# A change to a kernel

A Trainium2 kernel in raw Bass. Each change is traced through the code before it is run; then its result is given, and at the end why.

## The inputs

From the reference program:

~~~python
kernel_name = 'mk_seq_preln_d2_jaxref_r4_a28b4e'
~~~

The reference program's inputs, by name, type and shape:

~~~text
L0_attn_x: float32 [8, 512, 256]
L0_attn_Wqkv: float32 [768, 256]
L0_attn_bqkv: float32 [768]
L0_attn_Wproj: float32 [256, 256]
L0_attn_bproj: float32 [256]
L0_ffn_gate_w: float32 [256, 8]
L0_ffn_w1: float32 [8, 256, 1024]
L0_ffn_b1: float32 [8, 1024]
L0_ffn_w2: float32 [8, 1024, 256]
L0_ffn_b2: float32 [8, 256]
L1_attn_W_Q: float32 [16, 256, 1]
L1_attn_W_K: float32 [16, 256, 1]
L1_attn_W_V: float32 [16, 256, 64]
L1_attn_W_O: float32 [256, 64, 16]
L1_attn_ln1_w: float32 [256]
L1_attn_ln1_b: float32 [256]
L1_attn_ln2_w: float32 [256]
L1_attn_ln2_b: float32 [256]
L1_attn_W1: float32 [256, 1024]
L1_attn_b1: float32 [1024]
L1_attn_W2: float32 [1024, 256]
L1_attn_b2: float32 [256]
L1_ffn_router_w: float32 [256, 64]
L1_ffn_router_b: float32 [64]
L1_ffn_w1: float32 [64, 256, 64]
L1_ffn_b1: float32 [64, 64]
L1_ffn_w2: float32 [64, 64, 256]
L1_ffn_b2: float32 [64, 256]
L1_ffn_sw1: float32 [2, 256, 512]
L1_ffn_sb1: float32 [2, 512]
L1_ffn_sw2: float32 [2, 512, 256]
L1_ffn_sb2: float32 [2, 256]
~~~

## The kernel

This version passes the check below. Parts that the changes do not touch are left out, as marked.

~~~python
from contextlib import ExitStack
import numpy as np
import concourse.bass as bass
from concourse import mybir
F32 = mybir.dt.float32
F32R = mybir.dt.float32r
BF16 = mybir.dt.bfloat16
I32 = mybir.dt.int32
U32 = mybir.dt.uint32
ALU = mybir.AluOpType
ACT = mybir.ActivationFunctionType
AX = mybir.AxisListType
P = 128
B, S, D = 8, 512, 256
TOKENS = B * S
NT = TOKENS // P
TB = S // P
KC = D // P
# ... lines 19 to 25 left out
        self.sem = ctx.enter_context(nc.semaphore(name))
        self.name, self.per_turn, self.base, self.n = name, per_turn, base, 0
    def tick(self, amount=1):
        self.n += amount
        return amount
    def at(self, count, turn=None):
        return (0 if turn is None else turn * self.per_turn) + (self.base + count)
# ... lines 33 to 53 left out
        def sb(name, shape, dt=F32):
            return ctx.enter_context(nc.sbuf_tensor("a0_" + name, shape, dt))
        def ps(name, shape=(P, 512), dt=F32):
            return ctx.enter_context(nc.psum_tensor("a0_" + name, list(shape), dt))
        def sig(name, per_turn=0):
            return Signal(ctx, nc, "a0_" + name, per_turn)
# ... lines 60 to 70 left out
        stats, mv = sb("stats", [P, NT, 6]), sb("mv", [P, NT, 2])
        var, rstd, newton, half, ones = (sb(n_, [P, NT]) for n_ in ("var", "rstd", "newton", "half", "ones"))
# ... lines 73 to 75 left out
        turned = sb("turned", [P, 2, H0, DH0])
# ... lines 77 to 96 left out
        ring = [ps(f"ring{k}", (P, 2 * S)) for k in range(3)]
# ... lines 98 to 125 left out
        loaded, w_split = sig("loaded"), sig("w_split")
        stat_step, refined = sig("stat_step"), sig("refined")
# ... lines 128 to 143 left out
        def turns(engine, prepare, body, finish):
            prepare()
            body(0, 0, False, True)
            with engine.Fori(0, (B - 2) // 2) as i:
                body(i * 2 + 1, 1, True, True)
                body(i * 2 + 2, 0, True, True)
            body(B - 1, 1, True, False)
            finish()
# ... lines 152 to 193 left out
                    sp.dma_start(const_raw[rows, 0, u, :], t["ident"][cut, :]).then_inc(loaded.sem, loaded.tick(16))
# ... lines 195 to 218 left out
            def body(s, m, before, more):
                if more:
                    add_bias(s + 1)
                    stack(s + 1, 1 - m, range(TB))
                    turn_step.close()
# ... lines 224 to 546 left out
def route0_phase(nc, g, t):
    with ExitStack() as ctx:
        def sb(name, shape, dt=F32):
            return ctx.enter_context(nc.sbuf_tensor("r0_" + name, shape, dt))
        def sig(name, per_turn=0, base=0):
            return Signal(ctx, nc, "r0_" + name, per_turn, base)
        gate_raw = sb("gate_raw", [P, KC, E0])
        gate_hi, gate_lo = sb("gate_hi", [P, KC, E0], F32R), sb("gate_lo", [P, KC, E0], F32R)
        tri_raw, tri, ones = sb("tri_raw", [P, P]), sb("tri", [P, P], BF16), sb("ones", [P, P], BF16)
        expert_ids, slot_ids = sb("expert_ids", [P, NT, E0]), sb("slot_ids", [1, MAPPED, E0])
        stats, mv = sb("stats", [P, NT, 6]), sb("mv", [P, NT, 2])
# ... lines 558 to 566 left out
        first = sb("first", [P, NT])
        both = [sb(f"both{k}", [P, NT, E0], BF16) for k in range(3)]
# ... lines 569 to 571 left out
        row_f, over = sb("row_f", [P, NT]), sb("over", [1, MAPPED])
# ... lines 573 to 576 left out
        loaded, split = sig("loaded"), sig("split")
        mean_var, rstd_ready, stat_step = sig("mean_var"), sig("rstd_ready"), sig("stat_step")
# ... lines 579 to 581 left out
        route_step, picked, ranked, rows_ready = sig("route_step"), sig("picked"), sig("ranked"), sig("rows_ready")
# ... lines 583 to 793 left out
def experts0_phase(nc, g, t):
    with ExitStack() as ctx:
        def sb(name, shape, dt=F32):
            return ctx.enter_context(nc.sbuf_tensor("e0_" + name, shape, dt))
        def sig(name, per_turn=0, base=0):
            return Signal(ctx, nc, "e0_" + name, per_turn, base)
        w1, w2 = sb("w1", [P, KC, F0]), sb("w2", [P, FC0, D])
        w1_parts = [[sb(f"w1_{part}{k}", [P, KC, F0], F32R) for part in ("hi", "lo")] for k in range(2)]
        w2_parts = [[sb(f"w2_{part}{k}", [P, FC0, D], F32R) for part in ("hi", "lo")] for k in range(2)]
        b1, b2 = [sb(f"b1_{k}", [P, FC0]) for k in range(2)], [sb(f"b2_{k}", [P, D]) for k in range(2)]
# ... lines 804 to 809 left out
        h_ps = ctx.enter_context(nc.psum_tensor("e0_h_ps", [P, FC0 * SLOT_TOKENS], F32))
# ... lines 811 to 926 left out
        def _(act):
# ... lines 928 to 931 left out
            with act.Fori(0, TURNS) as i:
                for k in range(2):
                    act.wait_ge(rest_loaded[k].sem, rest_loaded[k].at(48 * k, i))
                    for b in range(BANKS):
                        act.wait_ge(h_done.sem, h_done.at(k * BANKS + b + 1, i))
                        act.wait_ge(h_lo.sem, h_lo.at((k - 1) * BANKS + b + 1, i))
                        for f in range(PER_BANK * b, PER_BANK * (b + 1)):
                            at = f * SLOT_TOKENS
                            act.activation(h[:, f, :], h_ps[:, at:at + SLOT_TOKENS], ACT.Gelu,
                                           bias=b1[k][:, f:f + 1]).then_inc(h_ready.sem, h_ready.tick())
# ... lines 942 to 986 left out
HC = HD1 // P
F1 = 1024
FC1 = F1 // P
COS_EPS = 1e-6
def attention1_phase(nc, g, t):
    with ExitStack() as ctx:
        def sb(name, shape, dt=F32):
            return ctx.enter_context(nc.sbuf_tensor("a1_" + name, shape, dt))
        def ps(name):
            return ctx.enter_context(nc.psum_tensor("a1_" + name, [P, S], F32))
        def sig(name, per_turn=0, base=0):
            return Signal(ctx, nc, "a1_" + name, per_turn, base)
        QUAD = 32
        ROWS = QUAD + H1
        parts = lambda name, shape: [sb(f"{name}_{part}", shape, F32R) for part in ("hi", "lo")]
        wqk, wv, wo = parts("wqk", [P, KC, 2, ROWS]), parts("wv", [P, KC, HD1]), parts("wo", [P, HC, D])
        w1, w2 = parts("w1", [P, KC, F1]), parts("w2", [P, FC1, D])
        scale1, shift1, scale2, shift2 = (sb(n_, [P, KC]) for n_ in ("scale1", "shift1", "scale2", "shift2"))
# ... lines 1005 to 1011 stand in the diff
        nothing, two_rows = sb("nothing", [P, P], F32R), sb("two_rows", [P, P], F32R)
        b2_raw, b2_rows = sb("b2_raw", [1, D]), sb("b2_rows", [P, 2, D], F32R)
        stats, mv = sb("stats", [P, NT, 6]), sb("mv", [P, NT, 2])
# ... lines 1015 to 1020 left out
        zn = sb("zn", [P, TB, D])
        yT = sb("yT", [P, KC, S])
        front_T = [parts(f"frontT{m}", [P, KC, S]) for m in range(2)]
        back_T = parts("backT", [P, KC, S])
# ... lines 1025 to 1036 stand in the diff
        loaded, piece_hi, split = sig("loaded"), sig("piece_hi"), sig("split")
        staged = [sig(f"staged{k}") for k in range(3)]
# ... lines 1039 to 1047 stand in the diff
                3), sig("refined2", 12)
        x_plus = sig("x_plus", TB)
        znB, trB, yB_full, yB_hi, yB_lo = sig("znB", TB), sig("trB", KC), sig("yB_full", KC), sig("yB_hi", KC), sig("yB_lo", KC)
        up_done, hid_ready, hid_hi, hid_lo, down_done = (sig(n_, FC1) for n_ in ("up_done", "hid_ready", "hid_hi", "hid_lo",
                "down_done"))
        added = sig("added", TB, 1)
        block = ctx.enter_context(nc.Block())
# ... lines 1055 to 1072 stand in the diff
                (scale1[:, :], t["ln1_w"][:, :]), (shift1[:, :], t["ln1_b"][:, :]),
                (scale2[:, :], t["ln2_w"][:, :]), (shift2[:, :], t["ln2_b"][:, :]),
                (b1[:, :], t["b1_1"][:, :]), (b2_raw[:, :], t["b2_1"].unsqueeze(0)),
                (both[:, :], t["both"][:, :]), (phase[:, :], t["phase"][:, :]),
            ):
                sp.dma_start(dst, src).then_inc(loaded.sem, loaded.tick(16))
# ... lines 1079 to 1083 left out
            def store_rows(s, m):
                sp.wait_ge(rows_ready.sem, rows_ready.at(1, s))
                for j in range(2):
                    rows = slice(j * QUAD, j * QUAD + H1)
                    sp.dma_start(rows_store[m, j], trig[rows, 1, :]).then_inc(rows_stored.sem, rows_stored.tick(16))
                    sp.dma_start(rows_store[m, 2 + j], den[rows, :]).then_inc(rows_stored.sem, rows_stored.tick(16))
                sp.wait_ge(rows_stored.sem, rows_stored.at(64, s))
            def spread_rows(s, m, c):
                k = c % RINGS
                for e in range(2):
                    row = rows_store[m, :, 2 * c + e, :].unsqueeze(0).broadcast_to([DH1, 4, S])
                    sp.dma_start(spread[k][e * DH1:(e + 1) * DH1, :, :], row).then_inc(spread_landed[k].sem, 16)
            def store_tokens(s):
# ... lines 1097 to 1123 stand in the diff
                if n >= RING:
                    pool.wait_ge(combined.sem, combined.at(2 * (n - RING + 1)))
                for k in range(2):
                    pool.indirect_dma_start(
                        out=got(n, k), out_offset=None, in_=t["sorted_y"][:, :],
                        in_offset=bass.IndirectOffsetOnAxis(ap=g.row[k][:, n:n + 1],
# ... lines 1130 to 1132 left out
            def refine(s):
                pool.wait_ge(seeded2.sem, seeded2.at(3, s))
                refined2.n = 0
                rsqrt_refine(pool, refined2, s, rstd2[:, :], half2[:, :], newton2[:, :], three_halves[:, 0, 0:TB])
            def residual(s):
                for n in range(TB):
# ... lines 1139 to 1172 stand in the diff
            dve.memset(b2_rows[:, :, :].bitcast(F32), 0.0).then_inc(stat_step.sem, stat_step.tick())
            dve.memset(two_rows[:, :].bitcast(F32), 0.0).then_inc(stat_step.sem, stat_step.tick())
            dve.wait_ge(stat_step.sem, stat_step.at(stat_step.n))
            for k in range(2):
                dve.memset(two_rows[k * QUAD:k * QUAD + 1, :].bitcast(F32), 1.0).then_inc(stat_step.sem, stat_step.tick())
            def low_weights(pieces):
                for m in pieces:
                    _, _, c, n = BIG[m]
                    dve.wait_ge(piece_hi.sem, piece_hi.at(m + 1))
                    dve.tensor_tensor(part_of(m, 1), raw(m, c, n), part_of(m, 0), ALU.subtract).then_inc(split.sem, split.tick())
# ... lines 1183 to 1205 left out
            for k in range(2):
                dve.tensor_tensor(b2_rows[QUAD:QUAD + 1, k, :], b2_raw[:, :], b2_rows[0:1, 0, :],
                                  ALU.subtract).then_inc(stat_step.sem, stat_step.tick())
            dve.wait_ge(stat_step.sem, stat_step.at(stat_step.n))
            dve.wait_ge(refined.sem, refined.at(12))
            dve.tensor_tensor(minus[:, :], mv[:, :, 0], rstd[:, :], ALU.mult).then_inc(stat_step.sem, stat_step.tick())
            dve.wait_ge(stat_step.sem, stat_step.at(stat_step.n))
            dve.tensor_scalar(minus[:, :], minus[:, :], -1.0, None, ALU.mult).then_inc(stat_step.sem, stat_step.tick())
            dve.wait_ge(stat_step.sem, stat_step.at(stat_step.n))
            token = lambda ap, s, n: ap[:, bass.ds(s * TB + n, 1)]
# ... lines 1216 to 1222 stand in the diff
                    c = int(at[3])
                    dve.wait_ge(yF_hi.sem, yF_hi.at(c + 1, s))
                    dve.tensor_tensor(front_T[m][1][:, c, :], yT[:, c, :], front_T[m][0][:, c, :],
                                      ALU.subtract).then_inc(yF_lo.sem, yF_lo.tick())
                if at == "keys":
                    dve.wait_ge(trig_ready.sem, trig_ready.at(1, s))
                    dve.tensor_tensor_scan(run[0:ROWS, :], ones[0:ROWS, :].broadcast_to([ROWS, S]), trig[:, 1, :], 0.0,
                                           ALU.mult, ALU.add).then_inc(front_step.sem, front_step.tick())
                    dve.wait_ge(front_step.sem, front_step.at(1, s))
# ... lines 1232 to 1243 stand in the diff
                    back_step.n = seeded2.n = 0
                    dve.wait_ge(wo_done.sem, wo_done.at(HC, s))
                    for n in range(TB):
                        dve.scalar_tensor_tensor(out=mixed[:, n, :], in0=g.x[:, s * TB + n, :], scalar=token(rstd, s, n),
                                                 in1=tile_of(wo_ps, n),
                                                 op0=ALU.mult, op1=ALU.add).then_inc(mixed_ready.sem, mixed_ready.tick())
                    for n in range(TB):
                        dve.wait_ge(mixed_ready.sem, mixed_ready.at(n + 1, s))
# ... lines 1252 to 1266 left out
                if at == "low":
                    for c in range(KC):
                        dve.wait_ge(yB_hi.sem, yB_hi.at(c + 1, s))
                        dve.tensor_tensor(back_T[1][:, c, :], yT[:, c, :], back_T[0][:, c, :],
                                          ALU.subtract).then_inc(yB_lo.sem, yB_lo.tick())
                if at == "add":
                    dve.wait_ge(down_done.sem, down_done.at(FC1, s))
                    dve.wait_ge(x_plus.sem, x_plus.at(TB, s))
                    for n in range(TB):
# ... lines 1276 to 1320 stand in the diff
                act.wait_ge(staged[m % 3].sem, staged[m % 3].at(16 * (m // 3 + 1)))
                act.activation(part_of(m, 0), raw(m, c, n), ACT.Copy).then_inc(piece_hi.sem, piece_hi.tick())
            act.wait_ge(split.sem, split.at(len(BIG)))
            def channels(s, c, ps_, done, full, high, dst, scale, shift):
                act.wait_ge(done.sem, done.at(c + 1, s))
                act.activation(yT[:, c, :], ps_[:, :], ACT.Identity, bias=shift[:, c:c + 1],
                               scale=scale[:, c:c + 1]).then_inc(full.sem, full.tick())
                act.wait_ge(full.sem, full.at(c + 1, s))
# ... lines 1329 to 1389 stand in the diff
            TERMS = ((0, 0), (0, 1), (1, 0))
            def product(out, pairs):
                ops = [(l[a], r[b]) for l, r in pairs for a, b in TERMS]
                for m, (l, r) in enumerate(ops):
                    last = pe.matmul(out, l, r, start=(m == 0), stop=(m == len(ops) - 1))
                return last
            def tiles_product(banks, left, right, c, chunks, opening):
                for bank in banks if c == 0 else ():
                    pe.matmul(bank[:, :], opening[:, :], b2_rows[:, :, :].rearrange("p k d -> p (k d)"), start=True, stop=False)
                for n in range(TB):
                    for m, (a, b) in enumerate(TERMS):
# ... lines 1401 to 1494 stand in the diff
CH = ROUTED + SHARED
FAR = -3.0e38
def experts1_phase(nc, g, t, out):
    with ExitStack() as ctx:
        def sb(name, shape, dt=F32):
            return ctx.enter_context(nc.sbuf_tensor("e1_" + name, shape, dt))
        def ps(name):
            return ctx.enter_context(nc.psum_tensor("e1_" + name, [P, 512], F32))
        def sig(name, per_turn=0, base=0):
            return Signal(ctx, nc, "e1_" + name, per_turn, base)
        parts = lambda name, shape: [sb(f"{name}_{part}", shape, F32R) for part in ("hi", "lo")]
        w1, w2 = parts("w1", [P, KC, CH * P]), parts("w2", [P, CH, D])
        BIASES = E1 + 2
        b2 = sb("b2", [P, D])
        b1 = sb("b1", [P, CH])
        router, router_b = sb("router", [P, KC, E1]), sb("router_b", [P, E1])
        SPREADS = 3
        spread = [sb(f"spread{k}", [P, S]) for k in range(SPREADS)]
        top8 = sb("top8", [P, TB, TOPK1])
        stats, mv = top8[:, :, 0:6], sb("mv", [P, TB, 2])
# ... lines 1515 to 1525 left out
        share_store = nc.dram_tensor("share_store", [E1, S], F32, kind="Internal").ap()
# ... lines 1527 to 1529 left out
        h_ps = [ps("h0_ps"), ps("h1_ps")]
# ... lines 1531 to 1541 left out
        spread_landed = [sig(f"spread_landed{k}", 32 * len(range(k, ROUTED, SPREADS))) for k in range(SPREADS)]
        y_hi, y_lo = sig("y_hi", KC), sig("y_lo", KC)
        up_done, h_ready = sig("up_done", CH), sig("h_ready", CH)
        scaled = sig("scaled", ROUTED)
        h_hi, h_lo, down_done = sig("h_hi", CH), sig("h_lo", CH), sig("down_done", CH - 1)
        y_done, added = sig("y_done", TB), sig("added", TB, 1)
# ... lines 1548 to 1550 left out
        STAGES = [stage_buf[:, :], x_res[:, :, :].rearrange("p a b -> p (a b)")]
        flat = lambda tile: tile[:, :, :].rearrange("p a b -> p (a b)")
        PIECES = []
# ... lines 1554 to 1562 left out
        def turns(engine, prepare, body):
            prepare(0, None)
            body(0, True, True)
            with engine.Fori(0, B - 2) as i:
                body(i + 1, True, False)
            body(B - 1, False, False)
# ... lines 1569 to 1631 left out
            def refine(i):
                pool.wait_ge(prep.sem, prep.at(SEEDED, i))
                refined.n = 0
                rsqrt_refine(pool, refined, i, rstd[:, :], half[:, :], newton[:, :], g.three_halves[:, :])
            def body(i, more, first):
                if more:
                    refine(i + 1)
# ... lines 1639 to 1814 left out
                def up(c):
                    if first and c % 8 == 0:
                        pe.wait_ge(w_ready.sem, w_ready.at(AHEAD + GROUP * (c // 8) + 2))
                    if c >= 2:
                        pe.wait_ge(h_ready.sem, h_ready.at(c - 1, i))
                    ops = [(w1[a][:, k, c * P:(c + 1) * P], yT[b][:, k, :]) for k in range(KC) for a, b in TERMS]
                    for m, (l, r) in enumerate(ops):
                        last = pe.matmul(h_ps[c % 2][:, :], l, r, start=(m == 0), stop=(m == len(ops) - 1))
                    last.then_inc(up_done.sem, up_done.tick())
# ... lines 1824 to 1854 left out
        g.ident = ctx.enter_context(nc.sbuf_tensor("ident_f32", [P, P], F32))
        g.three_halves = ctx.enter_context(nc.sbuf_tensor("three_halves", [P, TB], F32))
        g.scratch = ctx.enter_context(nc.sbuf_tensor("scratch", [P, 16], F32))
        t["x3"] = nc.dram_tensor("x3", [B, P, TB, D], F32, kind="Internal").ap()
# ... lines 1859 to 1881 left out
    angles = (pos[:, None] / np.float32(10000.0) ** (np.arange(0, DH0, 2,
                                                               dtype=np.float32) / np.float32(DH0))).astype(np.float32)
# ... lines 1884 to 1903 left out
    out["both"] = np.tile(np.eye(32, 48, dtype=np.float32) + np.eye(32, 48, 32, dtype=np.float32), (4, 1))
# ... lines 1905 to 1931 left out
    for name, value in layouts({k: _np.asarray(v_) for k, v_ in inputs.items()}).items():
# ... lines 1933 to 1937 left out
~~~

## The check

Each version is built for the chip and then run in the instruction-level simulator with its race detector on. The run must end, and the outputs must be finite and agree with the reference within bounds. A version can fail by a data race, a semaphore race, a deadlock, NaN or inf, wrong values, a read of memory that it has not written, or a refusal by the build. The simulator fills memory that was never written with NaN and refuses most reads of bytes that still belong to an earlier tile.

## Change 1, to the kernel above

~~~diff
--- before.py
+++ after.py
@@ -1005,7 +1005,7 @@
         b1 = sb("b1", [P, FC1])
         phase = sb("phase", [P, 1])
         both = sb("both", [P, ROWS])
-        ones, carrier = sb("ones", [P, 1]), sb("carrier", [P, 1])
+        ones, floor = sb("ones", [P, 1]), sb("floor", [P, 1])
         RINGS = 2
         spread = [sb(f"spread{k}", [P, 4, S]) for k in range(RINGS)]
         rows_store = nc.dram_tensor("rows_store", [2, 4, H1, S], F32, kind="Internal").ap()
@@ -1025,12 +1025,13 @@
         trig = sb("trig", [ROWS, 2, S])
         run, den = sb("run", [P, S]), sb("den", [ROWS, S])
         values_heads, running_hidden = sb("values_heads", [P, 4, S]), sb("running_hidden", [P, 4, S])
-        values, heads = ([values_heads[:, k + m, :] for m in range(2)] for k in (0, 2))
-        running, hidden = ([running_hidden[:, k + m, :] for m in range(2)] for k in (0, 2))
+        heads = [values_heads[:, 2 + m, :] for m in range(2)]
+        zf = values_heads[:, 0:2, :].rearrange("p a (b d) -> p (a b) d", d=D)
+        hidden = [running_hidden[:, 2 + m, :] for m in range(2)]
         weighted = sb("weighted", [P, 2, 2, S])
         head_parts = sb("head_parts", [P, 2, 2, S], F32R)
         hidden_parts = sb("hidden_parts", [P, 2, 2, S], F32R)
-        v_ps, f_ps, h_ps = [ps("v0_ps"), ps("v1_ps")], ps("f_ps"), ps("h_ps")
+        v_ps, run_ps, h_ps = [ps("v0_ps"), ps("v1_ps")], ps("run_ps"), ps("h_ps")
         wo_ps = [ps("wo0_ps"), ps("wo1_ps")]
         out_ps = [ps("out0_ps"), ps("out1_ps")]
         tile_of = lambda banks, n: banks[n // 2][:, (n % 2) * D:(n % 2 + 1) * D]
@@ -1039,9 +1040,10 @@
         stat_step, seeded, refined = sig("stat_step"), sig("seeded"), sig("refined")
         znF, trF, yF_full, yF_hi, yF_lo = sig("znF", TB), sig("trF", KC), sig("yF_full", KC), sig("yF_hi", KC), sig("yF_lo", KC)
         angles, tanhs, trig_ready = sig("angles", 2), sig("tanhs", 2), sig("trig_ready", 1)
-        front_step, den_in, den_done, rows_ready = sig("front_step", 3), sig("den_in", 1), sig("den_done", 1), sig("rows_ready", 1)
+        front_step, den_in, den_done, den_taken, rows_ready = sig("front_step", 2), sig("den_in", 1), sig("den_done", 1), sig(
+                "den_taken", 1), sig("rows_ready", 1)
         rows_stored, spread_landed = sig("rows_stored", 64), [sig(f"spread_landed{k}", 16 * HC) for k in range(RINGS)]
-        v_done, v_taken = sig("v_done", HC), sig("v_taken", HC)
+        v_done = sig("v_done", HC)
         weighted_ready, scanned, turned = sig("weighted_ready", 2 * HC), sig("scanned", 2 * HC), sig("turned", 2 * HC)
         heads_ready, heads_hi, heads_lo, wo_done = (sig(n_, HC) for n_ in ("heads_ready", "heads_hi", "heads_lo", "wo_done"))
         mixed_ready, back_step, seeded2, refined2 = sig("mixed_ready", TB), sig("back_step", 2 * TB + 2), sig("seeded2",
@@ -1055,18 +1057,15 @@
         RING = TB
         got = lambda n, k: (zn, mixed)[k][:, n % RING, :]
         gathered, combined = [sig(f"gathered{m}") for m in range(RING)], sig("combined")
-        UPS = {2: (0,), 3: (1,), 4: (2, 3), 5: (4,), 6: (5, 6), 7: (7,)}
         RAW = [weighted[:, :, :, :].rearrange("p a b s -> p (a b s)")] + [tile[:, :,
                                                                                :].rearrange("p a s -> p (a s)") for tile in (values_heads, running_hidden)]
         raw = lambda m, c, n: RAW[m % 3][:, 0:c * n].rearrange("p (c n) -> p c n", c=c)
         BIG = ((wqk, "wqk", KC, 2 * ROWS), (wv, "wv", KC, HD1), (wo, "wo", HC, D),
                (w1, "w1_1", KC, F1), (w2, "w2_1", FC1, D))
         part_of = lambda m, k: BIG[m][0][k][:, :, :, :].rearrange("p c q r -> p c (q r)") if BIG[m][0] is wqk else BIG[m][0][k][:, :, :]
-        def turns(engine, front, body, tail):
-            front()
-            for s in range(B):
-                body(s, s % 2, s > 0, s < B - 1)
-            tail()
+        CHUNKS, BACK = B * HC, HC + 4
+        STAGES = CHUNKS + BACK + 2
+        live = lambda s: 0 <= s < B
         @block.sync
         def _(sp):
             for dst, src in (
@@ -1097,27 +1096,21 @@
                 sp.wait_ge(added.sem, added.at(TB, s))
                 sp.dma_start(t["x3"][s:s + 1, :, :, :].rearrange("o p n d -> p (o n) d"),
                              g.x[:, s * TB:(s + 1) * TB, :]).then_inc(loaded.sem, loaded.tick(16))
-            def first():
-                store_rows(0, 0)
-                for c in range(RINGS):
-                    spread_rows(0, 0, c)
-            def body(s, m, more_back, more_front):
-                for c in range(HC):
-                    if c == 2 and s >= 2:
-                        store_tokens(s - 2)
-                    if c + RINGS == HC and more_front:
-                        store_rows(s + 1, 1 - m)
-                    if c + RINGS < HC or more_front:
-                        sp.wait_ge(turned.sem, turned.at(2 * (c + 1), s))
-                    if c + RINGS < HC:
-                        spread_rows(s, m, c + RINGS)
-                    elif more_front:
-                        spread_rows(s + 1, 1 - m, c + RINGS - HC)
-            def tail():
-                for s in (B - 2, B - 1):
-                    store_tokens(s)
-                sp.wait_ge(loaded.sem, loaded.at(loaded.n))
-            turns(sp, first, body, tail)
+            store_rows(0, 0)
+            for c in range(RINGS):
+                spread_rows(0, 0, c)
+            for n in range(STAGES):
+                s, c = n // HC, n % HC
+                if c == 6 and live(s + 1):
+                    store_rows(s + 1, (s + 1) % 2)
+                if n + RINGS < CHUNKS:
+                    ahead = n + RINGS
+                    sp.wait_ge(turned.sem, turned.at(2 * (n + 1)))
+                    spread_rows(ahead // HC, ahead // HC % 2, ahead % HC)
+                if c == 5 and live(s - 2):
+                    store_tokens(s - 2)
+            store_tokens(B - 1)
+            sp.wait_ge(loaded.sem, loaded.at(loaded.n))
         @block.gpsimd
         def _(pool):
             for n in range(NT):
@@ -1139,34 +1132,30 @@
                     pool.wait_ge(mixed_ready.sem, mixed_ready.at(n + 1, s))
                     pool.tensor_tensor(g.x[:, s * TB + n, :], g.x[:, s * TB + n, :], mixed[:, n, :],
                                        ALU.add).then_inc(x_plus.sem, x_plus.tick())
-            def low_hidden(s, c):
-                pool.wait_ge(hid_hi.sem, hid_hi.at(c + 1, s))
-                pool.tensor_tensor(hidden_parts[:, c % 2, 1, :], hidden[c % 2][:, :], hidden_parts[:, c % 2, 0, :],
-                                   ALU.subtract).then_inc(hid_lo.sem, hid_lo.tick())
-            def body(s, m, back, front):
-                for c in range(HC):
-                    for u in UPS.get(c, ()) if back else ():
-                        low_hidden(s - 1, u)
-                    pool.wait_ge(turned.sem, turned.at(2 * (c + 1), s))
-                    if c >= 2:
-                        pool.wait_ge(heads_lo.sem, heads_lo.at(c - 1, s))
-                    pool.tensor_tensor(heads[c % 2][:, :], weighted[:, c % 2, 0, :], weighted[:, c % 2, 1, :],
+            for n in range(STAGES):
+                s, c, done, u = n // HC, n % HC, n - 1, n - BACK
+                if 0 <= u < CHUNKS:
+                    pool.wait_ge(hid_hi.sem, hid_hi.at(u + 1))
+                    pool.tensor_tensor(hidden_parts[:, u % 2, 1, :], hidden[u % 2][:, :], hidden_parts[:, u % 2, 0, :],
+                                       ALU.subtract).then_inc(hid_lo.sem, hid_lo.tick())
+                if c == 2 and live(s - 1):
+                    residual(s - 1)
+                if 0 <= done < CHUNKS:
+                    pool.wait_ge(turned.sem, turned.at(2 * (done + 1)))
+                    if done >= 2:
+                        pool.wait_ge(heads_lo.sem, heads_lo.at(done - 1))
+                    pool.tensor_tensor(heads[done % 2][:, :], weighted[:, done % 2, 0, :], weighted[:, done % 2, 1, :],
                                        ALU.add).then_inc(heads_ready.sem, heads_ready.tick())
-                    pool.wait_ge(heads_hi.sem, heads_hi.at(c + 1, s))
-                    pool.tensor_tensor(head_parts[:, c % 2, 1, :], heads[c % 2][:, :], head_parts[:, c % 2, 0, :],
+                    pool.wait_ge(heads_hi.sem, heads_hi.at(done + 1))
+                    pool.tensor_tensor(head_parts[:, done % 2, 1, :], heads[done % 2][:, :], head_parts[:, done % 2, 0, :],
                                        ALU.subtract).then_inc(heads_lo.sem, heads_lo.tick())
-                    if back and c == 2:
-                        residual(s - 1)
-                refine(s)
-            def tail():
-                residual(B - 1)
-                for c in range(FC1):
-                    low_hidden(B - 1, c)
-            turns(pool, lambda: None, body, tail)
+                if c == 1 and live(s - 1):
+                    refine(s - 1)
         @block.vector
         def _(dve):
             dve.memset(three_halves[:, :, :], 1.5).then_inc(stat_step.sem, stat_step.tick())
             dve.memset(ones[:, :], 1.0).then_inc(stat_step.sem, stat_step.tick())
+            dve.memset(floor[:, :], COS_EPS).then_inc(stat_step.sem, stat_step.tick())
             dve.memset(newton[:, :, :], 0.0).then_inc(added.sem, added.base)
             dve.memset(run[:, :], 0.0).then_inc(stat_step.sem, stat_step.tick())
             dve.memset(nothing[:, :].bitcast(F32), 0.0).then_inc(stat_step.sem, stat_step.tick())
@@ -1216,7 +1205,7 @@
             def front(s, m, at):
                 if at == "norm":
                     for n in range(TB):
-                        dve.tensor_scalar(zn[:, n, :], g.x[:, s * TB + n, :], mv[:, bass.ds(s * TB + n, 1), 0],
+                        dve.tensor_scalar(zf[:, n, :], g.x[:, s * TB + n, :], mv[:, bass.ds(s * TB + n, 1), 0],
                                           token(twice, s, n),
                                           ALU.subtract, ALU.mult).then_inc(znF.sem, znF.tick())
                 if at in ("low0", "low1"):
@@ -1232,12 +1221,9 @@
                     dve.tensor_tensor(run[0:ROWS, :], trig[:, 0, :], run[0:ROWS, :], ALU.mult).then_inc(den_in.sem,
                             den_in.tick())
                 if at == "queries":
-                    dve.wait_ge(den_done.sem, den_done.at(1, s))
-                    dve.tensor_scalar(den[:, :], f_ps[0:ROWS, :], COS_EPS, None, ALU.add).then_inc(front_step.sem,
-                            front_step.tick())
+                    dve.wait_ge(den_taken.sem, den_taken.at(1, s))
+                    dve.reciprocal(den[:, :], den[:, :]).then_inc(front_step.sem, front_step.tick())
                     dve.wait_ge(front_step.sem, front_step.at(2, s))
-                    dve.reciprocal(den[:, :], den[:, :]).then_inc(front_step.sem, front_step.tick())
-                    dve.wait_ge(front_step.sem, front_step.at(3, s))
                     dve.tensor_tensor(den[:, :], trig[:, 0, :], den[:, :], ALU.mult).then_inc(rows_ready.sem, rows_ready.tick())
             def back(s, at):
                 if at == "mix":
@@ -1276,45 +1262,60 @@
                         dve.scalar_tensor_tensor(out=g.x[:, s * TB + n, :], in0=tile_of(out_ps, n),
                                                  scalar=token(minus, s, n), in1=g.x[:, s * TB + n, :],
                                                  op0=ALU.add, op1=ALU.add).then_inc(added.sem, added.tick())
-            FRONT = {1: "norm", 2: "low0", 3: "low1", 5: "keys", 6: "queries"}
-            def body(s, m, more_back, more_front):
-                for c in range(HC):
-                    ring = c % 2
-                    dve.wait_ge(v_taken.sem, v_taken.at(c + 1, s))
-                    dve.wait_ge(spread_landed[ring].sem, spread_landed[ring].at(32 * (c // RINGS + 1), s))
-                    if c >= 2:
-                        dve.wait_ge(heads_ready.sem, heads_ready.at(c - 1, s))
-                    for j in range(2):
-                        dve.tensor_tensor(weighted[:, ring, j, :], values[ring][:, :], spread[ring][:, j, :],
-                                          ALU.mult).then_inc(weighted_ready.sem, weighted_ready.tick())
-                    for j in range(2):
-                        dve.wait_ge(weighted_ready.sem, weighted_ready.at(2 * c + j + 1, s))
-                        dve.tensor_tensor_scan(running[j][:, :], ones[:, :].broadcast_to([P, S]), weighted[:, ring, j, :],
-                                               0.0, ALU.mult, ALU.add).then_inc(scanned.sem, scanned.tick())
-                    for j in range(2):
-                        dve.wait_ge(scanned.sem, scanned.at(2 * c + j + 1, s))
-                        dve.tensor_tensor(weighted[:, ring, j, :], running[j][:, :], spread[ring][:, 2 + j, :],
-                                          ALU.mult).then_inc(turned.sem, turned.tick())
-                    if more_back and c == 0:
-                        back(s - 1, "norm")
-                    if more_back and c == 1:
-                        back(s - 1, "low")
-                    if more_front and c in FRONT:
-                        if more_back and FRONT[c] == "norm":
-                            dve.wait_ge(trB.sem, trB.at(KC, s - 1))
-                        front(s + 1, 1 - m, FRONT[c])
-                if more_back:
-                    dve.wait_ge(x_plus.sem, x_plus.at(TB, s - 1))
-                back(s, "mix")
-                if more_back:
-                    back(s - 1, "add")
-            def first():
-                for at in ("norm", "low0", "low1", "keys", "queries"):
-                    front(0, 0, at)
-            def tail():
-                for at in ("norm", "low", "add"):
-                    back(B - 1, at)
-            turns(dve, first, body, tail)
+            def weigh_keys(n, j):
+                k, out = n % 2, run_ps if j == 0 else v_ps[n % 2]
+                dve.tensor_tensor(out[:, :], v_ps[k][:, :], spread[k][:, j, :],
+                                  ALU.mult).then_inc(weighted_ready.sem, weighted_ready.tick())
+            def sum_up(n, j):
+                row = run_ps if j == 0 else v_ps[n % 2]
+                dve.wait_ge(weighted_ready.sem, weighted_ready.at(2 * n + j + 1))
+                dve.tensor_tensor_scan(row[:, :], ones[:, :].broadcast_to([P, S]), row[:, :], 0.0, ALU.mult,
+                                       ALU.add).then_inc(scanned.sem, scanned.tick())
+            def weigh_queries(n, j):
+                k, row = n % 2, run_ps if j == 0 else v_ps[n % 2]
+                dve.wait_ge(scanned.sem, scanned.at(2 * n + j + 1))
+                if n >= 2:
+                    dve.wait_ge(heads_ready.sem, heads_ready.at(n - 1))
+                dve.tensor_tensor(weighted[:, k, j, :], row[:, :], spread[k][:, 2 + j, :],
+                                  ALU.mult).then_inc(turned.sem, turned.tick())
+            for at in ("norm", "low0", "low1", "keys", "queries"):
+                front(0, 0, at)
+            front(1, 1, "norm")
+            for n in range(STAGES):
+                s, c, m = n // HC, n % HC, (n // HC + 1) % 2
+                if n < CHUNKS:
+                    dve.wait_ge(v_done.sem, v_done.at(n + 1))
+                    dve.wait_ge(spread_landed[n % RINGS].sem, spread_landed[n % RINGS].at(32 * (n // RINGS + 1)))
+                    if n:
+                        dve.wait_ge(turned.sem, turned.at(2 * n - 1))
+                    weigh_keys(n, 0)
+                if 0 < n <= CHUNKS:
+                    weigh_queries(n - 1, 1)
+                if n < CHUNKS:
+                    sum_up(n, 0)
+                    weigh_keys(n, 1)
+                    weigh_queries(n, 0)
+                    sum_up(n, 1)
+                if c == 7 and live(s + 2):
+                    dve.wait_ge(trF.sem, trF.at(KC, s + 1))
+                    front(s + 2, s % 2, "norm")
+                if c == 1 and live(s + 1):
+                    front(s + 1, m, "low0")
+                    front(s + 1, m, "low1")
+                if c == 3 and live(s + 1):
+                    front(s + 1, m, "keys")
+                if c == 5 and live(s + 1):
+                    front(s + 1, m, "queries")
+                if c == 1 and live(s - 1):
+                    if s >= 2:
+                        dve.wait_ge(x_plus.sem, x_plus.at(TB, s - 2))
+                    back(s - 1, "mix")
+                if c == 2 and live(s - 1):
+                    back(s - 1, "norm")
+                if c == 3 and live(s - 1):
+                    back(s - 1, "low")
+                if c == 4 and live(s - 2):
+                    back(s - 2, "add")
         @block.scalar
         def _(act):
             for m, (w, _, c, n) in enumerate(BIG):
@@ -1329,61 +1330,48 @@
                 act.activation(dst[0][:, c, :], yT[:, c, :], ACT.Copy).then_inc(high.sem, high.tick())
             def front(s, m, at):
                 if at in ("turn0", "turn1"):
-                    channels(s, int(at[4]), f_ps, trF, yF_full, yF_hi, front_T[m], scale1, shift1)
+                    channels(s, int(at[4]), h_ps, trF, yF_full, yF_hi, front_T[m], scale1, shift1)
                 if at == "angles":
                     for q in range(2):
                         act.wait_ge(angles.sem, angles.at(q + 1, s))
-                        act.activation(trig[:, q, :], f_ps[0:ROWS, :], ACT.Tanh).then_inc(tanhs.sem, tanhs.tick())
+                        act.activation(trig[:, q, :], h_ps[0:ROWS, :], ACT.Tanh).then_inc(tanhs.sem, tanhs.tick())
                     act.wait_ge(tanhs.sem, tanhs.at(2, s))
                     act.activation(trig[:, :, :], trig[:, :, :], ACT.Sin, scale=float(np.pi / 4),
                                    bias=phase[0:ROWS, :]).then_inc(trig_ready.sem, trig_ready.tick())
+                if at == "denominator":
+                    act.wait_ge(den_done.sem, den_done.at(1, s))
+                    act.activation(den[:, :], h_ps[0:ROWS, :], ACT.Identity, bias=floor[0:ROWS, :]).then_inc(den_taken.sem,
+                            den_taken.tick())
             def back_channel(s, c):
                 channels(s, c, h_ps, trB, yB_full, yB_hi, back_T, scale2, shift2)
-            def hidden_chunk(s, c):
-                act.wait_ge(up_done.sem, up_done.at(c + 1, s))
-                if c >= 2:
-                    act.wait_ge(hid_lo.sem, hid_lo.at(c - 1, s))
-                act.activation(hidden[c % 2][:, :], h_ps[:, :], ACT.Gelu_apprx_tanh,
-                               bias=b1[:, c:c + 1]).then_inc(hid_ready.sem, hid_ready.tick())
-                act.wait_ge(hid_ready.sem, hid_ready.at(c + 1, s))
-                if c >= 2:
-                    act.wait_ge(down_done.sem, down_done.at(c - 1, s))
-                act.activation(hidden_parts[:, c % 2, 0, :], hidden[c % 2][:, :], ACT.Copy).then_inc(hid_hi.sem, hid_hi.tick())
-            def value_chunk(s, c):
-                act.wait_ge(v_done.sem, v_done.at(c + 1, s))
-                if c >= 2:
-                    act.wait_ge(weighted_ready.sem, weighted_ready.at(2 * (c - 1), s))
-                act.activation(values[c % 2][:, :], v_ps[c % 2][:, :], ACT.Copy).then_inc(v_taken.sem, v_taken.tick())
-            FRONT = {1: "turn0", 2: "turn1", 4: "angles"}
-            def body(s, m, more_back, more_front):
-                value_chunk(s, 0)
-                for c in range(HC):
-                    if more_back and c == 1:
-                        back_channel(s - 1, 1)
-                    for u in UPS.get(c, ()) if more_back else ():
-                        hidden_chunk(s - 1, u)
-                    if c + 1 < HC:
-                        value_chunk(s, c + 1)
-                    if more_front and c in FRONT:
-                        if more_back and c == 1:
-                            act.wait_ge(yB_lo.sem, yB_lo.at(KC, s - 1))
-                        front(s + 1, 1 - m, FRONT[c])
-                    act.wait_ge(heads_ready.sem, heads_ready.at(c + 1, s))
-                    if c >= 2:
-                        act.wait_ge(wo_done.sem, wo_done.at(c - 1, s))
-                    act.activation(head_parts[:, c % 2, 0, :], heads[c % 2][:, :], ACT.Copy).then_inc(heads_hi.sem,
+            def hidden_chunk(u):
+                act.wait_ge(up_done.sem, up_done.at(u + 1))
+                if u >= 2:
+                    act.wait_ge(hid_lo.sem, hid_lo.at(u - 1))
+                act.activation(hidden[u % 2][:, :], h_ps[:, :], ACT.Gelu_apprx_tanh,
+                               bias=b1[:, u % FC1:u % FC1 + 1]).then_inc(hid_ready.sem, hid_ready.tick())
+                act.wait_ge(hid_ready.sem, hid_ready.at(u + 1))
+                if u >= 2:
+                    act.wait_ge(down_done.sem, down_done.at(u - 1))
+                act.activation(hidden_parts[:, u % 2, 0, :], hidden[u % 2][:, :], ACT.Copy).then_inc(hid_hi.sem, hid_hi.tick())
+            for at in ("turn0", "turn1", "angles", "denominator"):
+                front(0, 0, at)
+            FRONT = {0: "turn0", 1: "turn1", 2: "angles", 4: "denominator"}
+            for n in range(STAGES):
+                s, c, done, u = n // HC, n % HC, n - 1, n - BACK
+                if 0 <= u < CHUNKS:
+                    hidden_chunk(u)
+                if c == 3 and live(s - 1):
+                    back_channel(s - 1, 0)
+                    back_channel(s - 1, 1)
+                if c in FRONT and live(s + 1):
+                    front(s + 1, (s + 1) % 2, FRONT[c])
+                if 0 <= done < CHUNKS:
+                    act.wait_ge(heads_ready.sem, heads_ready.at(done + 1))
+                    if done >= 2:
+                        act.wait_ge(wo_done.sem, wo_done.at(done - 1))
+                    act.activation(head_parts[:, done % 2, 0, :], heads[done % 2][:, :], ACT.Copy).then_inc(heads_hi.sem,
                             heads_hi.tick())
-                    if more_back and c == 0:
-                        back_channel(s - 1, 0)
-            def first():
-                for at in ("turn0", "turn1", "angles"):
-                    front(0, 0, at)
-            def tail():
-                for c in range(KC):
-                    back_channel(B - 1, c)
-                for c in range(FC1):
-                    hidden_chunk(B - 1, c)
-            turns(act, first, body, tail)
         @block.tensor
         def _(pe):
             pe.wait_ge(split.sem, split.at(len(BIG)))
@@ -1401,94 +1389,103 @@
                         last = pe.matmul(tile_of(banks, n), left[:, c % 2, a, n * P:(n + 1) * P], right[b][:, c, :],
                                          start=False, stop=(c == chunks - 1 and m == 2 and n % 2 == 1))
                 return last
-            def turn_tokens(ps_, c):
+            def turn_tokens(src, c):
                 for n in range(TB):
-                    last = pe.transpose(ps_[:, n * P:(n + 1) * P], zn[:, n, c * P:(c + 1) * P], g.ident[:, :])
+                    last = pe.transpose(h_ps[:, n * P:(n + 1) * P], src[:, n, c * P:(c + 1) * P], g.ident[:, :])
                 return last
-            def value(s, m, c):
-                if c >= 2:
-                    pe.wait_ge(v_taken.sem, v_taken.at(c - 1, s))
-                elif s:
-                    pe.wait_ge(v_taken.sem, v_taken.at(HC - 1 + c, s - 1))
-                product(v_ps[c % 2][:, :], [([w[:, k, c * P:(c + 1) * P] for w in wv],
-                                      [y[:, k, :] for y in front_T[m]]) for k in range(KC)]).then_inc(v_done.sem, v_done.tick())
-            def front(s, m, at):
-                if at == "turn0":
-                    pe.wait_ge(znF.sem, znF.at(TB, s))
-                    if s:
-                        pe.wait_ge(front_step.sem, front_step.at(2, s - 1))
-                    turn_tokens(f_ps, 0).then_inc(trF.sem, trF.tick())
-                if at == "turn1":
-                    pe.wait_ge(yF_full.sem, yF_full.at(1, s))
-                    turn_tokens(f_ps, 1).then_inc(trF.sem, trF.tick())
-                if at == "angles":
-                    pe.wait_ge(yF_lo.sem, yF_lo.at(KC, s))
-                    for q in range(2):
-                        if q:
-                            pe.wait_ge(tanhs.sem, tanhs.at(1, s))
-                        product(f_ps[0:ROWS, :], [([w[:, k, q, :] for w in wqk],
-                                                   [y[:, k, :] for y in front_T[m]]) for k in range(KC)]).then_inc(angles.sem, angles.tick())
-                if at == "denominator":
-                    pe.wait_ge(den_in.sem, den_in.at(1, s))
-                    pe.matmul(f_ps[0:ROWS, :], both[:, :], run[:, :], start=True, stop=True).then_inc(den_done.sem,
-                            den_done.tick())
-            def back_turn(s, c):
-                if c == 0:
-                    pe.wait_ge(znB.sem, znB.at(TB, s))
+            def value(n):
+                s, c = n // HC, n % HC
+                if n >= 2:
+                    pe.wait_ge(turned.sem, turned.at(2 * (n - 1)))
+                product(v_ps[n % 2][:, :], [([w[:, k, c * P:(c + 1) * P] for w in wv],
+                                             [y[:, k, :] for y in front_T[s % 2]]) for k in range(KC)]).then_inc(v_done.sem,
+                        v_done.tick())
+            def turn_front(s, c):
+                pe.wait_ge(znF.sem, znF.at(TB, s))
+                turn_tokens(zf, c).then_inc(trF.sem, trF.tick())
+            def turn_back(s, c):
+                pe.wait_ge(znB.sem, znB.at(TB, s))
+                if c:
+                    pe.wait_ge(yB_full.sem, yB_full.at(c, s))
+                turn_tokens(zn, c).then_inc(trB.sem, trB.tick())
+            def find_angles(s):
+                pe.wait_ge(yF_lo.sem, yF_lo.at(KC, s))
+                for q in range(2):
+                    if q:
+                        pe.wait_ge(tanhs.sem, tanhs.at(2 * s + 1))
+                    product(h_ps[0:ROWS, :], [([w[:, k, q, :] for w in wqk],
+                                               [y[:, k, :] for y in front_T[s % 2]]) for k in range(KC)]).then_inc(angles.sem,
+                            angles.tick())
+            def denominator(s):
+                pe.wait_ge(den_in.sem, den_in.at(1, s))
+                pe.matmul(h_ps[0:ROWS, :], both[:, :], run[:, :], start=True, stop=True).then_inc(den_done.sem,
+                        den_done.tick())
+            def up(u):
+                if u % FC1 == 0:
+                    pe.wait_ge(yB_lo.sem, yB_lo.at(KC, u // FC1))
                 else:
-                    pe.wait_ge(yB_full.sem, yB_full.at(c, s))
-                turn_tokens(h_ps, c).then_inc(trB.sem, trB.tick())
-            def up(s, c):
-                if c == 0:
-                    pe.wait_ge(yB_lo.sem, yB_lo.at(KC, s))
-                else:
-                    pe.wait_ge(hid_ready.sem, hid_ready.at(c, s))
+                    pe.wait_ge(hid_ready.sem, hid_ready.at(u))
+                c = u % FC1
                 product(h_ps[:, :], [([w[:, k, c * P:(c + 1) * P] for w in w1],
                                       [y[:, k, :] for y in back_T]) for k in range(KC)]).then_inc(up_done.sem, up_done.tick())
-            def down(s, c):
-                if c == 0:
-                    pe.wait_ge(added.sem, added.at(0, s))
-                pe.wait_ge(hid_lo.sem, hid_lo.at(c + 1, s))
-                tiles_product(out_ps, hidden_parts, w2, c, FC1, two_rows).then_inc(down_done.sem, down_done.tick())
-            def weigh(s, c):
-                pe.wait_ge(heads_lo.sem, heads_lo.at(c + 1, s))
-                tiles_product(wo_ps, head_parts, wo, c, HC, nothing).then_inc(wo_done.sem, wo_done.tick())
-            FRONT = {1: "turn0", 2: "turn1", 4: "angles", 5: "denominator"}
-            def body(s, m, more_back, more_front):
-                for c in range(HC):
-                    if c + 1 < HC:
-                        value(s, m, c + 1)
-                    if more_back and c == 1:
-                        back_turn(s - 1, 1)
-                    if more_back:
-                        for u in UPS.get(c, ()):
-                            up(s - 1, u)
-                            if u:
-                                down(s - 1, u - 1)
-                    if c:
-                        weigh(s, c - 1)
-                    if more_back and c == 0:
-                        back_turn(s - 1, 0)
-                    if more_front and c in FRONT:
-                        front(s + 1, 1 - m, FRONT[c])
-                if more_front:
-                    value(s + 1, 1 - m, 0)
-                if more_back:
-                    down(s - 1, FC1 - 1)
-                weigh(s, HC - 1)
-            def first():
-                for at in ("turn0", "turn1", "angles", "denominator"):
-                    front(0, 0, at)
-                value(0, 0, 0)
-            def tail():
-                for c in range(KC):
-                    back_turn(B - 1, c)
-                for c in range(FC1):
-                    up(B - 1, c)
-                    if c:
-                        down(B - 1, c - 1)
-                down(B - 1, FC1 - 1)
-            turns(pe, first, body, tail)
+            def down(u):
+                if u % FC1 == 0:
+                    pe.wait_ge(added.sem, added.at(0, u // FC1))
+                pe.wait_ge(hid_lo.sem, hid_lo.at(u + 1))
+                tiles_product(out_ps, hidden_parts, w2, u % FC1, FC1, two_rows).then_inc(down_done.sem, down_done.tick())
+            def weigh(n):
+                if n % HC == 0 and n:
+                    pe.wait_ge(mixed_ready.sem, mixed_ready.at(TB, n // HC - 1))
+                pe.wait_ge(heads_lo.sem, heads_lo.at(n + 1))
+                tiles_product(wo_ps, head_parts, wo, n % HC, HC, nothing).then_inc(wo_done.sem, wo_done.tick())
+            turn_front(0, 0)
+            pe.wait_ge(yF_full.sem, yF_full.at(1, 0))
+            turn_front(0, 1)
+            find_angles(0)
+            pe.wait_ge(tanhs.sem, tanhs.at(2, 0))
+            denominator(0)
+            value(0)
+            for n in range(STAGES):
+                s, c, u = n // HC, n % HC, n - BACK
+                if n + 1 < CHUNKS:
+                    value(n + 1)
+                if 0 <= u < CHUNKS:
+                    if live(s + 1) and c == 1:
+                        pe.wait_ge(yF_full.sem, yF_full.at(1, s + 1))
+                    if live(s + 1) and c == 2:
+                        pe.wait_ge(yF_full.sem, yF_full.at(2, s + 1))
+                    if live(s + 1) and c == 3:
+                        pe.wait_ge(tanhs.sem, tanhs.at(2, s + 1))
+                    if live(s + 1) and c == 5:
+                        pe.wait_ge(den_taken.sem, den_taken.at(1, s + 1))
+                    up(u)
+                if live(s + 1) and c in (0, 1, 2, 4):
+                    if 0 <= u < CHUNKS:
+                        pe.wait_ge(hid_ready.sem, hid_ready.at(u + 1))
+                    if c == 0:
+                        if s == 0:
+                            pe.wait_ge(den_taken.sem, den_taken.at(1, 0))
+                        turn_front(s + 1, 0)
+                    if c == 1:
+                        pe.wait_ge(yF_full.sem, yF_full.at(1, s + 1))
+                        turn_front(s + 1, 1)
+                    if c == 2:
+                        pe.wait_ge(yF_full.sem, yF_full.at(2, s + 1))
+                        find_angles(s + 1)
+                    if c == 4:
+                        pe.wait_ge(tanhs.sem, tanhs.at(2, s + 1))
+                        denominator(s + 1)
+                if live(s - 1) and c == 3:
+                    if live(s + 1):
+                        pe.wait_ge(tanhs.sem, tanhs.at(2, s + 1))
+                    if 0 <= u < CHUNKS:
+                        pe.wait_ge(hid_ready.sem, hid_ready.at(u + 1))
+                    turn_back(s - 1, 0)
+                    turn_back(s - 1, 1)
+                if 0 <= u - 1 < CHUNKS:
+                    down(u - 1)
+                if 0 <= n - 2 < CHUNKS:
+                    weigh(n - 2)
 E1, TOPK1, F1E = 64, 8, 64
 ROUTED = E1 * F1E // P
 SHARED = 2 * 512 // P
~~~

### Trace

1. Hunks in order.
- `carrier` becomes `floor` [P,1].
- `values` and `running` go; `zf` is a view of `values_heads[:, 0:2]`; bank `f_ps` becomes `run_ps`.
- `front_step` drops to 2 per turn, `den_taken` arrives, `v_taken` goes.
- `turns` and `UPS` go; `CHUNKS`, `BACK`, `STAGES`, `live` arrive.
- SP, Pool, DVE, ACT and PE bodies become flat loops over `STAGES`. DVE works in PSUM on `v_ps` and `run_ps`, and `h_ps` serves both fronts and backs.

2. Constants. The old `UPS` needs c = 7, so HC is at least 8. `raw` of `wo` has HC*256 columns in a 2048-wide buffer, so HC is at most 8. Thus CHUNKS = 64, BACK = 12, STAGES = 64 + 12 + 2 = 78, and n runs 0..77. The last trip has s = 9, c = 5.

3. Are the new operands legal? Banks: v0, v1, run, h, wo0, wo1, out0, out1 make 8, as before. `weigh_keys` reads one PSUM tensor and one SBUF tensor and writes fp32 PSUM. The scan reads `ones` from SBUF and `row` from PSUM. The Trainium skill allows at most one PSUM tensor input on VectorE, and each form keeps to it. Pool reads `weighted`, in SBUF. `zf` merges steps 512 and 256 into four rows of 256, which is regular. `floor` is set by `dve.memset(floor[:, :], COS_EPS)`, and ACT reads it only after `den_done`, which follows DVE's `den_in`.

4. DVE counts. At stage n the order is keys(n,0), queries(n-1,1), sum(n,0), keys(n,1), queries(n,0), sum(n,1). `turned` becomes 2n after queries(n-1,1) and 2n+1 after queries(n,0). keys(n,0) overwrites `run_ps` after `turned.at(2 * n - 1)`, which is queries(n-1,0), its last reader. The in-place keys(n,1) follows sum(n,0), which waited for keys(n,0). At n = 64, queries(63,1) runs through `0 < n <= CHUNKS`. The counts agree.

5. Does PE overwrite `v_ps` too soon? value(n) waits for `turned.at(2 * (n - 1))`: chunk n-2 has finished both its queries. For n = 2 the value is 2. DVE reaches 2 in stage 1 after `v_done` 2 and the second spread, neither of which needs value(2). There is no cycle. `spread` is refilled after `turned.at(2 * (n + 1))`, when all reads of chunk n are done.

6. `h_ps`, first trips. The prologue has turn_front(0,0), `yF_full` 1, turn_front(0,1), then angles after `yF_lo`, then `tanhs` 2, then the denominator. At n = 0 turn_front(1,0) waits for `den_taken` 1. At n = 8 (s = 1) no direct `den_taken` wait stands and u = -4. `znF.at(TB, 2)` comes from DVE's norm at n = 7, behind queries(1) at n = 5, which waited for `den_taken` of turn 1. That orders the write.

7. `h_ps`, middle trip s = 2. At n = 16 up(4) waits for `hid_ready` 4, then turn_front(3,0) waits for `hid_ready` 5. n = 17 waits for `yF_full`, n = 18 for its second count, n = 19 for `tanhs`. turn_back(1) follows `hid_ready.at(8)`. up(8) at n = 20 waits for `yB_lo`, and n = 21 waits for `den_taken`. ACT issues in the same order. The last turn_back(7) is at n = 67, and up(56) at n = 68 waits for `yB_lo`.

8. `yT`, `front_T`, `back_T`, `zf`, `zn`. Back channels write `yT` after angles, which followed `yF_lo`. turn0 of the next sequence follows PE's first up, which waited for `yB_lo`. `back_T` is rewritten after `trB`, behind the last up of the prior sequence on in-order PE. `zf` is rewritten after `trF.at(KC, s + 1)`. `zn` follows the previous `yB_hi`. `front_T` is rewritten after `trF`, behind the last value that reads it.

9. Could the mix cycle lock? At n = 9 DVE's mix(0) needs weigh(7), in PE stage 9. weigh(7) needs Pool's low head of chunk 7, in Pool stage 8. weigh(8) waits for `mixed_ready` in PE stage 10. Pool's refine at n = 9 comes after its head work, and DVE's norm at n = 10 needs it. down(8) at PE stage 21 waits for add(0), DVE stage 20, which needs down(7) in PE stage 20. All edges point backward. `mixed` is reused after `x_plus`.

10. `trig` and `den`. ACT's angles(2) at n = 10 follow `heads_ready` of chunk 8, whose spread came after `rows_stored` of sequence 1. The denominator copy into `den` is later still. The SP reads are ordered.

11. SP's tail. Stores run under `if c == 5 and live(s - 2)`. Trips: n = 21 stores sequence 0, n = 29 sequence 1, n = 69 (s = 8) sequence 6, n = 77 (s = 9) sequence 7, because 77 < 78 and `live(7)` holds. The line after the loop is `store_tokens(B - 1)`, also sequence 7. Is there a wait between the two? `store_tokens` holds `sp.wait_ge(added.sem, added.at(TB, s))`, met already the second time, and then `sp.dma_start(t["x3"][s:s + 1, ...` with an increment of `loaded`. SP's only wait on `loaded` stands after the second store. Two DMAs thus write all of `x3[7]` with nothing between them.

12. Does the shared SP queue order them? The Trainium skill, in DMA: Bandwidth & Descriptors, says an earlier descriptor on one queue may not have finished writing when a later one completes, and that only the completion semaphore orders DMAs. The two writes to `x3[7]` overlap unordered. The bytes are equal, so no value changes and the final `loaded` total still matches. Only the race rule is broken.

13. Remaining places. `carrier` may have a use in lines left out, which cannot be seen. `loaded.at(loaded.n)` counts both stores, so the end wait is met.

14. Weighing. Compute, PSUM and slot orders close. The fault met is the doubled store of the last sequence, an unordered write against write in DRAM, present on every schedule. It is harmless in value, which leaves a chance that the check lets it through. The forecast is a data race on `x3`.

Verdict before the run: it fails with a data race (chance of passing: 42 in 100).

### Result

The version failed with a data race.

~~~text
RaceCondition: Single-core race (core 0)
WRITE(x3) without proper synchronization with prior op WRITE(x3) that updates a1_loaded to 256, but this WRITE only waited on a1_loaded >= 208. Both are SDMA packets (numbered per (queue, engine) ring, over the whole run, in the order their producers registered them): prior is packets on HWDGE queue of SP (qSPDynamicHW) engines 0,1,2,3,4,5,6,7,8,9,10,11,12,13,14,15 (#409 on engine 0); current is packets on HWDGE queue of SP (qSPDynamicHW) engines 0,1,2,3,4,5,6,7,8,9,10,11,12,13,14,15 (#410 on engine 0): same ring (engine 0), but no packet from #409 up to (not including) #410 carries DMB or WB, [cut]
Prior Instruction I-7471 :  SP DMACopy wait:S[a1_added]>=33 out=[dt.float32@x3_set+917504:[[1024, 128], [1, 1024]]] in=[dt.float32@x_set+7168:[[8192, 128], [1, 1024]]] queue=qSPDynamicHW mode=Copy oob_is_err=True cce_op=AluOpType.bypass single_packet=False ant_dge_precooked=True  update:S[a1_loaded]+=16
Current Instruction I-7473 :  SP DMACopy wait:S[a1_added]>=33 out=[dt.float32@x3_set+917504:[[1024, 128], [1, 1024]]] in=[dt.float32@x_set+7168:[[8192, 128], [1, 1024]]] queue=qSPDynamicHW mode=Copy oob_is_err=True cce_op=AluOpType.bypass single_packet=False ant_dge_precooked=True  update:S[a1_loaded]+=16
~~~

## Trying a fix

Steps 11 and 12 found it. I-7471 and I-7473 both carry `a1_added` >= 33 (1 + 4 * 8) and offset 917504 (7 * 131072), sequence 7; the prior store brings `a1_loaded` to 256. The message is cut. The repair is to issue that store once, so the call after the loop goes.

~~~diff
--- before.py
+++ after.py
@@ -1110,5 +1110,4 @@
                 if c == 5 and live(s - 2):
                     store_tokens(s - 2)
-            store_tokens(B - 1)
             sp.wait_ge(loaded.sem, loaded.at(loaded.n))
         @block.gpsimd
~~~

Trips 21, 29 and so on to 77 store sequences 0 to 7 once each. The eight printed loads give 128 and eight stores give 256, and the closing wait follows `loaded.n`, so it falls to 256 with them. No store is lost. The remaining risk is a fault that the late race hid, such as wrong values or a race in the next phase, which the change does not touch. A pass is likely. Chance of passing: 88 in 100.

The patched version passed the check.

The run confirms that dropping the call after the loop removes the race, and that no second fault was hidden behind it for the check; the patched version was not run on a chip. It cures the fault by removing the duplicate write and adds no wait. It gives up no overlap and no part of the restructuring, since the stage loop still stores all eight sequences. The printed lines show no other doubled store to mend.

## Why change 1 failed

The deciding rule is in the Trainium skill's page DMA: Bandwidth & Descriptors: of two DMAs on one ring, the later write is not ordered after the earlier one by the ring alone, and the page's cure is a wait on the first one's completion semaphore between them.

Before the change, `body` stored `s - 2`, at most sequence 5, and `tail()` stored B - 2 and B - 1, so no sequence was stored twice.

By the code a chip would not be harmed: both DMAs copy the same unchanged bytes of `g.x`, and the final wait on `loaded` covers both (not run).

The trace in hindsight. Step 11 decided it, by running the last trip to n = 77, and step 12 gave the ordering rule; both hold. The patched version differs from the failing one only by the removed store, so its pass settles for the simulator the open doubt of step 13 about `carrier`, and bears out the PSUM, `h_ps` and cycle checks of steps 3 to 10 there. Step 13 rested on left-out lines for `carrier`, and said so; step 8's words on `zn` also lean on the left-out back norm.

To carry over. When a prologue, body and tail are flattened into one guarded stage loop, run the guard at the last stage by hand and check that no leftover tail call repeats the DMA store that this stage already issued, with no completion wait between the two.
